# A change to a kernel

A Trainium2 kernel in Tile for eight cores. Each change is traced through the code before it is run; then its result is given, and at the end why.

## The inputs

From the reference program:

~~~python
kernel_name = 'mk_seq_postln_d2_jaxref_r8_9a316b'
~~~

The reference program's inputs, by name, type and shape, before any split over the cores:

~~~text
L0_attn_x: bfloat16 [16, 256, 128]
L0_attn_q_w: bfloat16 [16, 64, 128]
L0_attn_q_b: bfloat16 [16, 1, 64]
L0_attn_k_w: bfloat16 [16, 64, 128]
L0_attn_k_b: bfloat16 [16, 1, 64]
L0_attn_v_w: bfloat16 [16, 64, 128]
L0_attn_v_b: bfloat16 [16, 1, 64]
L0_attn_l_w: bfloat16 [128, 1024]
L0_attn_l_b: bfloat16 [1, 128]
L0_ffn_gate_w: bfloat16 [64, 128]
L0_ffn_gate_bias: bfloat16 [64]
L0_ffn_Wg: bfloat16 [64, 88, 128]
L0_ffn_Wu: bfloat16 [64, 88, 128]
L0_ffn_Wd: bfloat16 [64, 128, 88]
L0_ffn_Sg: bfloat16 [176, 128]
L0_ffn_Su: bfloat16 [176, 128]
L0_ffn_Sd: bfloat16 [128, 176]
L1_attn_wq: bfloat16 [128, 128]
L1_attn_bq: bfloat16 [128]
L1_attn_wk: bfloat16 [128, 128]
L1_attn_bk: bfloat16 [128]
L1_attn_wv: bfloat16 [128, 128]
L1_attn_bv: bfloat16 [128]
L1_attn_wo: bfloat16 [128, 128]
L1_attn_bo: bfloat16 [128]
L1_attn_rot_cos: bfloat16 [512, 4]
L1_attn_rot_sin: bfloat16 [512, 4]
L1_ffn_CB: bfloat16 [128, 128]
L1_ffn_SCB: bfloat16 [128]
L1_ffn_bias: bfloat16 [128]
~~~

## The kernel

This version passes the check below.

~~~python
import contextlib
import numpy as np
import ml_dtypes
import concourse.bass as bass
from concourse import mybir
BF = mybir.dt.bfloat16
F32 = mybir.dt.float32
AF = mybir.ActivationFunctionType
OP = mybir.AluOpType
AX = mybir.AxisListType
def input_shard_spec():
    return {"L0_attn_x": (("core_a", "core_b", "hbm"), None, None)}
def _consts():
    ident = np.eye(128, dtype=np.float32)
    sel = np.zeros((128, 4, 128), np.float32)
    for eg in range(4):
        for p in range(128):
            sel[eg * 16 + p // 8, eg, p] = 1.0
    p = np.arange(128)
    kmask = np.zeros((128, 64), np.float32)
    kmask[:] = (((p % 32) // 8)[:, None] == (np.arange(64) // 16)[None, :])
    vmask = np.zeros((128, 32), np.float32)
    vmask[:] = (((p % 64) // 16)[:, None] == (np.arange(32) // 8)[None, :])
    rep8 = (np.arange(128)[None, :] % 8 == p[:, None]).astype(np.float32)
    return np.concatenate([ident, sel.reshape(128, 512), kmask, vmask, rep8], axis=1)
def kernel(tc, ins, outs):
    nc = tc.nc
    out = outs[0]
    PE, DVE, ACT, POOL, SP = nc.tensor, nc.vector, nc.scalar, nc.gpsimd, nc.sync
    cst_d = nc.inline_tensor(_consts().astype(ml_dtypes.bfloat16), name="cst_bf")
    id32_d = nc.inline_tensor(np.eye(128, dtype=np.float32), name="cst_id32")
    with (
        tc.sbuf_pool(name="w", bufs=1) as W,
        tc.sbuf_pool(name="work", bufs=2) as S,
        tc.psum_pool(name="ps", bufs=4) as PS,
        tc.psum_pool(name="pm", bufs=2) as PM,
        tc.psum_pool(name="pacc", bufs=2) as PA,
        contextlib.ExitStack() as stack,
        tc.manual_schedule(),
    ):
        def wt(shape, name, d=BF):
            return W.tile(shape, d, name=name)
        def mm(name="mm", d=F32):
            return PM.tile([128, 2048 // (4 if d == F32 else 2)], d, name=name, tag="mm")
        def sb(name="s"):
            return PS.tile([128, 512], F32, name=name, tag="s")
        l0 = contextlib.ExitStack()
        W0 = l0.enter_context(tc.sbuf_pool(name="l0", bufs=1))
        def w0(shape, name, d=BF):
            return W0.tile(shape, d, name=name)
        x_d = ins["L0_attn_x"]
        xT = w0([128, 512], "xT")
        wkT = w0([128, 1024], "wkT")
        wqT = w0([128, 1024], "wqT")
        wvT = w0([128, 1024], "wvT")
        kb = wt([128, 8], "kb")
        vb = w0([128, 1024], "vb")
        cst = wt([128, 128 + 512 + 64 + 32 + 128], "cst")
        ident = cst[:, 0:128]
        sel = cst[:, 128:640].rearrange("p (g q) -> p g q", g=4)
        kmask = cst[:, 640:704]
        vmask = cst[:, 704:736]
        rep8 = cst[:, 736:864]
        id32 = wt([128, 128], "id32", F32)
        xtok = wt([128, 4, 128], "xtok")
        def hpd(k):
            return ins[k][:, :, :].rearrange("h p d -> (h p) d")
        def bload(eng, key, n, name, pool=None):
            t = (pool or wt)([128, n], name)
            eng.dma_start(out=t[:], in_=ins[key][:, :].flatten().partition_broadcast(128)
                          if len(ins[key].shape) == 2 else ins[key][:].partition_broadcast(128))
            return t
        wdn = [wt([128, 16, 88], f"wdn{g}") for g in range(4)]
        lwT = w0([128, 8, 128], "lwT")
        gwT = wt([128, 64], "gwT")
        sgT = wt([128, 176], "sgT")
        suT = wt([128, 176], "suT")
        wgT = [wt([128, 128, 11], f"wgT{g}") for g in range(4)]
        wuT = [wt([128, 128, 11], f"wuT{g}") for g in range(4)]
        sdn = wt([128, 176], "sdn")
        def load_wdn(g):
            SP.dma_start(out=wdn[g][:], in_=ins["L0_ffn_Wd"][g * 16:(g + 1) * 16].rearrange("e h i -> h e i"))
        POOL.dma_start(out=kb[:], in_=ins["L0_attn_k_b"][:, :, :].flatten().rearrange("(a q) -> q a", q=128))
        mhalf = wt([128, 2], "mhalf", F32)
        POOL.memset(mhalf[:], -0.5)
        SP.dma_start_transpose(xT[:], x_d[:, :, :].rearrange("b s d -> (b s) d"))
        SP.dma_start_transpose(wkT[:], hpd("L0_attn_k_w"))
        SP.dma_start_transpose(wqT[:], hpd("L0_attn_q_w"))
        SP.dma_start_transpose(wvT[:], hpd("L0_attn_v_w"))
        SP.dma_start(out=vb[:], in_=ins["L0_attn_v_b"][:, :, :].flatten().partition_broadcast(128))
        POOL.dma_start(
            out=xtok[:].rearrange("p (b i) d -> p b (i d)", b=2),
            in_=x_d[:, :, :].rearrange("b (p i) d -> p b (i d)", i=2))
        lb = bload(POOL, "L0_attn_l_b", 128, "lb")
        POOL.dma_start(out=id32[:], in_=id32_d[:, :])
        gb = bload(POOL, "L0_ffn_gate_bias", 64, "gb")
        SP.dma_start(out=cst[:], in_=cst_d[:, :])
        load_wdn(0)
        SP.dma_start_transpose(lwT[:], ins["L0_attn_l_w"][:, :])
        SP.dma_start_transpose(gwT[:], ins["L0_ffn_gate_w"][:, :])
        SP.dma_start_transpose(sgT[:], ins["L0_ffn_Sg"][:, :])
        SP.dma_start_transpose(suT[:], ins["L0_ffn_Su"][:, :])
        SP.dma_start(out=sdn[:], in_=ins["L0_ffn_Sd"][:, :])
        for g in range(4):
            SP.dma_start_transpose(wgT[g][:].rearrange("d p a -> d (p a)"),
                                   ins["L0_ffn_Wg"][g * 16:(g + 1) * 16].rearrange("e i d -> (e i) d"))
            SP.dma_start_transpose(wuT[g][:].rearrange("d p a -> d (p a)"),
                                   ins["L0_ffn_Wu"][g * 16:(g + 1) * 16].rearrange("e i d -> (e i) d"))
            if g < 3:
                load_wdn(g + 1)
        sq = {}
        for k in ("wk", "wq", "wv", "wo"):
            sq[k] = wt([128, 128], k + "T1")
            SP.dma_start_transpose(sq[k][:], ins["L1_attn_" + k][:, :])
        cbT0 = wt([128, 128], "cbT0")
        SP.dma_start_transpose(cbT0[:], ins["L1_ffn_CB"][:, :])
        xr = wt([128, 4, 128], "xr", F32)
        POOL.tensor_tensor(xr[:], xtok[:], lb[:].unsqueeze(1).to_broadcast([128, 4, 128]), op=OP.add)
        dmy = wt([128, 1], "dmy", F32)
        wdT = [wt([128, 11, 128], f"wdT{g}") for g in range(4)]
        sdT = wt([128, 2, 128], "sdT")
        def prep_wd(k):
            tp = mm("wdp", BF)
            if k == 6:
                for s in range(2):
                    PE.transpose(tp[:88, s * 128:(s + 1) * 128], sdn[:, s * 88:(s + 1) * 88], ident)
                DVE.tensor_copy(sdT[:88].rearrange("p s h -> p (s h)"), tp[:88, :256])
                return
            idx = list(range(k * 8, min(k * 8 + 8, 44)))
            for n, t in enumerate(idx):
                g, a = divmod(t, 11)
                PE.transpose(tp[:, n * 128:(n + 1) * 128],
                             wdn[g][:].rearrange("h e i -> h (e i)")[:, a:1408:11], ident)
            n0 = 0
            while n0 < len(idx):
                g, a = divmod(idx[n0], 11)
                n1 = n0
                while n1 < len(idx) and idx[n1] // 11 == g:
                    n1 += 1
                DVE.tensor_copy(wdT[g][:, a:a + n1 - n0, :],
                                tp[:, n0 * 128:n1 * 128].rearrange("p (a h) -> p a h", h=128))
                n0 = n1
        P1 = {}
        def load_l1():
            P1["bo"] = bload(SP, "L1_attn_bo", 128, "bo")
            P1["scb"] = bload(SP, "L1_ffn_SCB", 128, "scb")
            P1["fb"] = bload(SP, "L1_ffn_bias", 128, "fb")
            bvr = P1["bvr"] = wt([128, 64], "bvr")
            r8 = P1["r8"] = wt([8, 34], "r8")
            SP.dma_start(out=r8[:, 0:16], in_=ins["L1_attn_bq"][:].rearrange("(c d) -> d c", d=8))
            SP.dma_start(out=r8[:, 16:32], in_=ins["L1_attn_bk"][:].rearrange("(c d) -> d c", d=8))
            for two in range(2):
                SP.dma_start(out=r8[two:8:2, 32:33], in_=ins["L1_attn_rot_cos"][256].unsqueeze(1))
                SP.dma_start(out=r8[two:8:2, 33:34], in_=ins["L1_attn_rot_sin"][256].unsqueeze(1))
            for half in range(2):
                SP.dma_start(
                    out=bvr[half * 64:(half + 1) * 64, :].rearrange("p (j d) -> p j d", d=8),
                    in_=ins["L1_attn_bv"][:].rearrange("(j c d) -> c j d", c=2, d=8)[half].partition_broadcast(64))
            csd = P1["csd"] = wt([128, 8], "csd")
            SP.dma_start(out=csd[:, 0:4], in_=ins["L1_attn_rot_cos"][256].partition_broadcast(128))
            SP.dma_start(out=csd[:, 4:8], in_=ins["L1_attn_rot_sin"][256].partition_broadcast(128))
        load_l1()
        wks = wt([128, 16, 4, 8], "wks")
        wqs = wt([128, 16, 4, 8], "wqs")
        MB = wt([128, 16, 64], "MB")
        cbT = wt([128, 128], "cbT")
        r8s = wt([128, 34], "r8s", F32)
        bqr = r8s[:, 0:16]
        def prep_l1():
            sq2 = wt([128, 8], "sq2", F32)
            csd = P1["csd"]
            POOL.tensor_tensor(sq2[:], csd[:], csd[:], op=OP.mult)
            c2 = wt([128, 4], "c2", F32)
            POOL.tensor_tensor(c2[:], sq2[:, 0:4], sq2[:, 4:8], op=OP.add)
            kscale = wt([128, 4], "kscale", F32)
            POOL.tensor_scalar(kscale[:], c2[:], float(1.0 / np.sqrt(8.0)), None, op0=OP.mult)
            wk_sc = wt([128, 128], "wk_sc")
            POOL.tensor_tensor(
                wk_sc[:].rearrange("m (c k two) -> m c k two", c=16, two=2),
                sq["wk"][:].rearrange("m (c k two) -> m c k two", c=16, two=2),
                kscale[:].unsqueeze(1).unsqueeze(3).to_broadcast([128, 16, 4, 2]), op=OP.mult)
            POOL.tensor_copy(wks[:], wk_sc[:].rearrange("m (c d) -> m c d", d=8).unsqueeze(2).to_broadcast([128, 16, 4, 8]))
            POOL.tensor_copy(wqs[:], sq["wq"][:].rearrange("m (c d) -> m c d", d=8).unsqueeze(2).to_broadcast([128, 16, 4, 8]))
            r8p = mm("r8p")
            PE.matmul(r8p[:, :34], rep8[:8], P1["r8"][:], start=True, stop=True)
            DVE.tensor_copy(r8s[:], r8p[:, :34])
            cq2 = wt([128, 2], "cq2", F32)
            POOL.tensor_tensor(cq2[:], r8s[:, 32:34], r8s[:, 32:34], op=OP.mult)
            krow = wt([128, 1], "krow", F32)
            POOL.tensor_tensor(krow[:], cq2[:, 0:1], cq2[:, 1:2], op=OP.add)
            bks = wt([128, 16], "bks", F32)
            POOL.tensor_scalar(bks[:], r8s[:, 16:32], krow[:], float(1.0 / np.sqrt(8.0)), op0=OP.mult, op1=OP.mult)
            POOL.tensor_tensor(MB[:], kmask.unsqueeze(1).to_broadcast([128, 16, 64]),
                               bks[:].unsqueeze(2).to_broadcast([128, 16, 64]), op=OP.mult)
            sc127 = wt([128, 128], "sc127", F32)
            POOL.tensor_scalar(sc127[:], P1["scb"][:], 1.0 / 127.0, None, op0=OP.mult)
            POOL.tensor_tensor(cbT[:], cbT0[:], sc127[:], op=OP.mult)
        def layernorm(zp, res, y):
            z = S.tile([128, 2, 128], F32, name="z")
            DVE.tensor_tensor(z[:], zp, res, op=OP.add)
            st = S.tile([128, 2, 6], F32, name="st")
            mv = S.tile([128, 2, 2], F32, name="mv")
            for i in range(2):
                DVE.bn_stats(st[:, i, :], z[:, i, :])
            for i in range(2):
                DVE.bn_aggr(mv[:, i, :], st[:, i, :])
            ve = S.tile([128, 2], F32, name="ve")
            POOL.tensor_scalar(ve[:], mv[:, :, 1], 1e-5, None, op0=OP.add)
            rs = S.tile([128, 2], F32, name="rs")
            POOL.tensor_tensor(rs[:], ve[:], mhalf[:], op=OP.pow)
            for i in range(2):
                DVE.tensor_scalar(y[:, i, :], z[:, i, :], mv[:, i, 0:1], rs[:, i:i + 1],
                                  op0=OP.subtract, op1=OP.mult)
        V = w0([128, 4, 1024], "V")
        qT = w0([128, 8, 512], "qT")
        kT = w0([128, 8, 512], "kT")
        den0 = wt([128, 2, 8, 2, 2], "den0", F32)
        rden0 = wt([128, 2, 8, 2, 2], "rden0", F32)
        ctxT = w0([128, 8, 512], "ctxT")
        x1 = wt([128, 4, 128], "x1", F32)
        x1T = wt([128, 512], "x1T")
        x1Tl = wt([128, 512], "x1Tl")
        def proj_qk(hp):
            kp = mm()
            PE.matmul(kp[:], wkT[:, hp * 128:(hp + 1) * 128], xT[:], start=True, stop=True)
            DVE.tensor_scalar(kT[:, hp, :], kp[:], kb[:, hp:hp + 1], None, op0=OP.add)
            qp = mm()
            PE.matmul(qp[:], wqT[:, hp * 128:(hp + 1) * 128], xT[:], start=True, stop=True)
            if hp < 2 or hp % 2:
                ACT.activation(qT[:, hp, :], qp[:], AF.Copy)
            else:
                DVE.tensor_copy(qT[:, hp, :], qp[:])
        def proj_v(tt, half):
            vp = mm()
            PE.matmul(vp[:], xT[:, tt * 128:(tt + 1) * 128], wvT[:, half * 512:(half + 1) * 512], start=True, stop=True)
            DVE.tensor_tensor(V[:, tt, half * 512:(half + 1) * 512], vp[:], vb[:, half * 512:(half + 1) * 512], op=OP.add)
        def scores(b, hp):
            E = W0.tile([128, 2, 2, 256], BF, name="E", bufs=6)
            sps = [sb("s0"), sb("s1")]
            for kt in range(2):
                for hl in range(2):
                    r = slice(hl * 64, hl * 64 + 64)
                    c0 = b * 256 + kt * 128
                    PE.matmul(sps[hl][:, kt * 256:(kt + 1) * 256], kT[r, hp, c0:c0 + 128],
                              qT[r, hp, b * 256:(b + 1) * 256], start=True, stop=True)
            for hl in range(2):
                for kt in range(2):
                    ACT.activation(E[:, hl, kt, :], sps[hl][:, kt * 256:(kt + 1) * 256], AF.Exp,
                                   scale=0.125, accum_out=den0[:, b, hp, kt, hl:hl + 1])
            return E
        cps = {}
        def scale_v(b, hp):
            DVE.reciprocal(rden0[:, b, hp], den0[:, b, hp])
            vs = W0.tile([128, 2, 2, 64], BF, name="vs", bufs=5)
            POOL.tensor_tensor(
                vs[:], V[:, 2 * b:2 * b + 2, hp * 128:(hp + 1) * 128].rearrange("p k (h e) -> p k h e", h=2),
                rden0[:, b, hp].unsqueeze(3).to_broadcast([128, 2, 2, 64]), op=OP.mult)
            return vs
        def ctx(b, hp, E, vs):
            if hp % 2 == 0:
                cps[b] = PA.tile([128, 512], F32, name="cp", tag="acc")
            cp = cps[b]
            for kt in range(2):
                for hl in range(2):
                    PE.matmul(cp[hl * 64:hl * 64 + 64, (hp % 2) * 256:(hp % 2) * 256 + 256], vs[:, kt, hl, :],
                              E[:, hl, kt, :], start=(kt == 0), stop=(kt == 1))
            if hp % 2 == 1:
                DVE.tensor_copy(ctxT[:, hp - 1:hp + 1, b * 256:(b + 1) * 256],
                                cp[:].rearrange("p (h q) -> p h q", h=2))
        def oproj(b):
            yp = mm("yp")
            for i in range(2):
                for hp in range(8):
                    PE.matmul(yp[:, i * 128:(i + 1) * 128], ctxT[:, hp, b * 256 + i:(b + 1) * 256:2], lwT[:, hp, :],
                              start=(hp == 0), stop=(hp == 7))
            layernorm(yp[:, :256].rearrange("p (i d) -> p i d", i=2), xr[:, 2 * b:2 * b + 2, :], x1[:, 2 * b:2 * b + 2, :])
        def x1_t(b):
            tp = mm("tp")
            for i in range(2):
                PE.transpose(tp[:, i * 128:(i + 1) * 128], x1[:, 2 * b + i, :], id32[:])
            cs = slice(b * 256, (b + 1) * 256)
            ACT.activation(x1T[:, cs], tp[:, :256], AF.Copy)
            DVE.tensor_tensor(x1Tl[:, cs], tp[:, :256], x1T[:, cs], op=OP.subtract)
        def half_tile(n, b):
            R, wg, wu, _ = weights(n)
            gu = sb("gu")
            cs = slice(b * 256, (b + 1) * 256)
            PE.matmul(gu[:R, 0:256], wg, x1T[:, cs], start=True, stop=True)
            PE.matmul(gu[:R, 256:512], wu, x1T[:, cs], start=True, stop=True)
            if b == 0:
                live[n] = (S.tile([128, 512], BF, name="A0", bufs=HALF), S.tile([128, 512], BF, name="U0", bufs=HALF))
            A, U = live[n]
            ACT.activation(A[:R, cs], gu[:R, 0:256], AF.Silu)
            ACT.activation(U[:R, cs], gu[:R, 256:512], AF.Copy)
        tiles = [("s", s) for s in range(2)] + [(g, a) for g in range(4) for a in range(11)]
        NT, EARLY, HALF = len(tiles), 14, 8
        live = {}
        def weights(n):
            g, a = tiles[n]
            if g == "s":
                return 88, sgT[:, a * 88:(a + 1) * 88], suT[:, a * 88:(a + 1) * 88], sdT[:88, a, :]
            return 128, wgT[g][:, :, a], wuT[g][:, :, a], wdT[g][:, a, :]
        steps = [(b, hp) for b in range(2) for hp in range(8)]
        extra = {0: [lambda: proj_v(0, 0), lambda: proj_v(1, 0)],
                 2: [lambda: proj_v(0, 1)], 3: [lambda: proj_v(1, 1)],
                 5: [lambda: proj_v(2, 0)], 6: [lambda: proj_v(3, 0)], 7: [lambda: prep_wd(0)],
                 8: [lambda: proj_v(2, 1), lambda: proj_v(3, 1)], 9: [lambda: prep_wd(1)], 10: [lambda: prep_wd(2)],
                 11: [lambda: prep_wd(3), lambda: prep_wd(6)],
                 12: [lambda: oproj(0)], 13: [lambda: prep_wd(4)], 14: [lambda: x1_t(0), lambda: prep_wd(5)]}
        proj_qk(0)
        proj_qk(1)
        pend, pend2 = [], []
        for n, (b, hp) in enumerate(steps):
            pend.append((b, hp, scores(b, hp)))
            if b == 0 and hp + 2 < 8:
                proj_qk(hp + 2)
            if len(pend) > 1:
                pb, ph, E = pend.pop(0)
                pend2.append((pb, ph, E, scale_v(pb, ph)))
            for f in extra.get(n, []):
                f()
            if len(pend2) > 2:
                ctx(*pend2.pop(0))
        pb, ph, E = pend.pop(0)
        pend2.append((pb, ph, E, scale_v(pb, ph)))
        half_tile(0, 0)
        half_tile(1, 0)
        ctx(*pend2.pop(0))
        half_tile(2, 0)
        ctx(*pend2.pop(0))
        half_tile(3, 0)
        ctx(*pend2.pop(0))
        half_tile(4, 0)
        oproj(1)
        for n in range(5, HALF):
            half_tile(n, 0)
        x1_t(1)
        lg = mm("lg")
        for tt in range(4):
            cs = slice(tt * 128, (tt + 1) * 128)
            PE.matmul(lg[:, tt * 64:(tt + 1) * 64], x1T[:, cs], gwT[:], start=True, stop=False)
            PE.matmul(lg[:, tt * 64:(tt + 1) * 64], x1Tl[:, cs], gwT[:], start=False, stop=True)
        th = wt([128, 256], "th", F32)
        ACT.activation(th[:], lg[:, :256], AF.Tanh, scale=0.5)
        sc = wt([128, 4, 64], "sc", F32)
        DVE.tensor_scalar(sc[:].rearrange("p a e -> p (a e)"), th[:], 0.5, 0.5, op0=OP.mult, op1=OP.add)
        scc = wt([128, 4, 64], "scc", F32)
        DVE.tensor_tensor(scc[:], sc[:], gb[:].unsqueeze(1).to_broadcast([128, 4, 64]), op=OP.add)
        g3 = scc[:].rearrange("p a (g e) -> p (a g) e", e=8)
        hi = wt([128, 32, 4], "hi", F32)
        lo = wt([128, 32, 4], "lo", F32)
        DVE.tensor_tensor(hi[:], g3[:, :, 0:4], g3[:, :, 4:8], op=OP.max)
        DVE.tensor_tensor(lo[:], g3[:, :, 0:4], g3[:, :, 4:8], op=OP.min)
        for n in (2, 1):
            nh = wt([128, 32, n], f"hi{n}", F32)
            nl = wt([128, 32, n], f"lo{n}", F32)
            na = wt([128, 32, n], f"la{n}", F32)
            DVE.tensor_tensor(na[:], hi[:, :, 0:n], hi[:, :, n:2 * n], op=OP.min)
            DVE.tensor_tensor(nl[:], lo[:, :, 0:n], lo[:, :, n:2 * n], op=OP.max)
            DVE.tensor_tensor(nl[:], nl[:], na[:], op=OP.max)
            DVE.tensor_tensor(nh[:], hi[:, :, 0:n], hi[:, :, n:2 * n], op=OP.max)
            hi, lo = nh, nl
        NEG, POS = -1.0e30, 1.0e30
        gsx = wt([128, 4, 12], "gsx", F32)
        POOL.memset(gsx[:], NEG)
        DVE.tensor_tensor(gsx[:, :, 0:8], hi[:].rearrange("p (a g) o -> p a (g o)", a=4),
                          lo[:].rearrange("p (a g) o -> p a (g o)", a=4), op=OP.add)
        g8 = wt([128, 4, 8], "g8", F32)
        grep = wt([128, 4, 12], "grep", F32)
        for tt in range(4):
            DVE.max(g8[:, tt, :], gsx[:, tt, 0:8])
        DVE.memset(g8[:, :, 4:8], NEG)
        for tt in range(4):
            DVE.match_replace(grep[:, tt, :], g8[:, tt, :], gsx[:, tt, :], POS)
        gm = wt([128, 4, 8], "gm", F32)
        DVE.tensor_scalar(gm[:], grep[:, :, 0:8], 1.0e29, None, op0=OP.is_ge)
        msk = wt([128, 4, 64], "msk", F32)
        DVE.tensor_tensor(msk[:].rearrange("p a (g e) -> p (a g) e", e=8), g3,
                          gm[:].rearrange("p a g -> p (a g)").unsqueeze(2).to_broadcast([128, 32, 8]), op=OP.mult)
        e8 = wt([128, 4, 8], "e8", F32)
        rep = wt([128, 4, 64], "rep", F32)
        sw = wt([128, 4, 64], "sw", F32)
        swn = wt([128, 4], "swn", F32)
        for tt in range(4):
            DVE.max(e8[:, tt, :], msk[:, tt, :])
        for tt in range(4):
            DVE.match_replace(rep[:, tt, :], e8[:, tt, :], msk[:, tt, :], POS)
        for tt in range(4):
            DVE.scalar_tensor_tensor(sw[:, tt, :], rep[:, tt, :], 1.0e29, sc[:, tt, :], op0=OP.is_ge, op1=OP.mult,
                                     accum_out=swn[:, tt:tt + 1])
        swe = wt([128, 4], "swe", F32)
        DVE.tensor_scalar(swe[:], swn[:], 1e-20, None, op0=OP.add)
        swr = wt([128, 4], "swr", F32)
        DVE.reciprocal(swr[:], swe[:])
        rw = wt([128, 4, 64], "rw")
        for tt in range(4):
            DVE.tensor_scalar(rw[:, tt, :], sw[:, tt, :], swr[:, tt:tt + 1], 2.5, op0=OP.mult, op1=OP.mult)
        def rw_t():
            rwp = mm("rwp", BF)
            for tt in range(4):
                PE.transpose(rwp[:64, tt * 128:(tt + 1) * 128], rw[:, tt, :], ident)
            DVE.tensor_copy(rwT[:], rwp[:64, :512])
        def rw_bcast(g):
            bp = mm("bp")
            PE.matmul(bp[:], sel[:64, g, :], rwT[:], start=True, stop=True)
            if g % 2:
                ACT.activation(rwb[g][:], bp[:], AF.Copy)
            else:
                DVE.tensor_copy(rwb[g][:], bp[:])
        rwT = wt([64, 512], "rwT")
        rwb = [wt([128, 512], f"rwb{g}") for g in range(4)]
        l0.close()
        late = stack.enter_context(contextlib.ExitStack())
        moe = contextlib.ExitStack()
        every = late.enter_context(tc.sbuf_pool(name="late", bufs=1)).tile([128, 2, 8, 256], BF, name="every")
        M = moe.enter_context(tc.sbuf_pool(name="moe", bufs=1))
        acc = PA.tile([128, 512], F32, name="acc", tag="acc")
        def up_gate(n, by_act):
            R, wg, wu, _ = weights(n)
            pool = mm if n % 3 == 2 and n >= EARLY else sb
            gp, up = pool("gp"), pool("up")
            PE.matmul(gp[:R], wg, x1T[:], start=True, stop=True)
            PE.matmul(up[:R], wu, x1T[:], start=True, stop=True)
            A = M.tile([128, 512], BF, name="A", bufs=EARLY - HALF + 7)
            ACT.activation(A[:R], gp[:R], AF.Silu)
            if by_act:
                U = M.tile([128, 512], BF, name="U", bufs=EARLY - HALF + 6)
                ACT.activation(U[:R], up[:R], AF.Copy)
                up = U
            live[n] = (A, up)
        def gate1(n, eng):
            R = weights(n)[0]
            A, U = live[n]
            g = tiles[n][0]
            if g == "s":
                H = M.tile([128, 512], BF, name="H", bufs=10)
                DVE.tensor_tensor(H[:R], U[:R], A[:R], op=OP.mult)
                live[n] = (H, None)
                return
            B = M.tile([128, 512], BF, name="B", bufs=8)
            if eng is POOL:
                POOL.tensor_tensor(B[:], U[:], rwb[g][:], op=OP.mult)
                live[n] = (B, A[:])
            else:
                DVE.tensor_tensor(B[:], U[:], A[:], op=OP.mult)
                live[n] = (B, rwb[g][:])
        def gate2(n):
            B, other = live[n]
            if other is not None:
                H = M.tile([128, 512], BF, name="H", bufs=10)
                DVE.tensor_tensor(H[:], B[:], other, op=OP.mult)
                live[n] = (H, None)
            ready.append(n)
        order, ready = [], []
        def down(n):
            R, _, _, wd = weights(n)
            H, _ = live.pop(n)
            for tt in range(4):
                PE.matmul(acc[:, tt * 128:(tt + 1) * 128], H[:R, tt * 128:(tt + 1) * 128], wd,
                          start=(len(order) == 0 and tt == 0), stop=(len(order) == NT - 1 and tt == 3))
            order.append(n)
        for n in range(HALF):
            half_tile(n, 1)
        for n in range(HALF, EARLY - 1):
            up_gate(n, True)
        rw_t()
        rw_bcast(0)
        up_gate(EARLY - 1, True)
        for g in range(1, 4):
            rw_bcast(g)
        gate1(0, DVE)
        gate1(1, DVE)
        back = list(range(2, EARLY))
        ready += [0, 1]
        fast, slow, prev = [], [], None
        for n in range(EARLY, NT + 1):
            if n < NT:
                up_gate(n, n % 2 == 0)
                if n % 2 == 0:
                    gate1(n, POOL)
            while len(ready) > 2:
                down(ready.pop(0))
            if prev is not None and prev % 2:
                gate1(prev, DVE)
            if back and n % 5 in (0, 2):
                m = back.pop(0)
                gate1(m, DVE)
                fast.append(m)
            if fast:
                gate2(fast.pop(0))
            if prev is not None:
                if prev % 2:
                    fast.append(prev)
                    if slow:
                        gate2(slow.pop(0))
                else:
                    slow.append(prev)
            prev = n
            if n == EARLY + 8:
                prep_l1()
        rest = fast + slow
        for m in back:
            gate1(m, DVE)
            if rest:
                gate2(rest.pop(0))
            rest.append(m)
            while len(ready) > 2:
                down(ready.pop(0))
        for m in rest:
            gate2(m)
        for m in ready:
            down(m)
        ACT.activation(dmy[:], mhalf[:, 0:1], AF.Exp)
        moe.close()
        x2 = wt([128, 4, 128], "x2")
        x2r = wt([128, 4, 128], "x2r", F32)
        x2T = wt([128, 2, 256], "x2T")
        Kb = wt([128, 2, 16, 64], "Kb")
        Qm = wt([128, 2, 16, 4, 16], "Qm")
        Qa = wt([128, 2, 16, 2, 16], "Qa")
        Qs = wt([128, 2, 16, 16], "Qs")
        Qf = wt([128, 2, 2, 16, 8], "Qf")
        Vn = wt([128, 8, 64], "Vn")
        Vb = wt([128, 8, 8, 32], "Vb")
        mine = wt([128, 2, 256], "mine")
        wv_e = sq["wv"][:].rearrange("m (j c d) -> m c j d", c=2, d=8)
        kmb = kmask.unsqueeze(1).to_broadcast([128, 8, 64])
        bo, fb, bvr = P1["bo"], P1["fb"], P1["bvr"]
        def l1_norm(b):
            bs = slice(2 * b, 2 * b + 2)
            layernorm(acc[:, b * 256:(b + 1) * 256].rearrange("p (i d) -> p i d", i=2), x1[:, bs, :], x2[:, bs, :])
            POOL.tensor_tensor(x2r[:, bs, :], x2[:, bs, :], bo[:].unsqueeze(1).to_broadcast([128, 2, 128]), op=OP.add)
            tp = mm("tp2", BF)
            for i in range(2):
                PE.transpose(tp[:, i * 128:(i + 1) * 128], x2[:, 2 * b + i, :], ident)
            DVE.tensor_copy(x2T[:, b, :].rearrange("d (p i) -> d i p", i=2),
                            tp[:, :256].rearrange("d (i p) -> d i p", i=2))
        def l1_proj(b, wsrc, half, dst):
            kp = mm("kp")
            for c8 in range(8):
                c = half * 8 + c8
                for g in range(4):
                    PE.matmul(kp[g * 32:(g + 1) * 32, c8 * 64:(c8 + 1) * 64],
                              wsrc[:, c].rearrange("m h d -> m (h d)"),
                              x2T[:, b, g * 64:(g + 1) * 64], start=True, stop=True)
            DVE.tensor_tensor(dst[:, b, half * 8:half * 8 + 8].rearrange("r c h t -> r c (h t)")
                              if len(dst.shape) == 5 else dst[:, b, half * 8:half * 8 + 8],
                              kp[:].rearrange("r (c t) -> r c t", c=8), kmb, op=OP.mult)
        def l1_k(b, half):
            l1_proj(b, wks, half, Kb)
            cs = slice(half * 8, half * 8 + 8)
            DVE.tensor_tensor(Kb[:, b, cs], Kb[:, b, cs], MB[:, cs], op=OP.add)
        def l1_q(b, half):
            l1_proj(b, wqs, half, Qm)
        def l1_qfin(b):
            DVE.tensor_tensor(Qa[:, b].rearrange("r c h t -> r c (h t)"),
                              Qm[:, b, :, 0:2].rearrange("r c h t -> r c (h t)"),
                              Qm[:, b, :, 2:4].rearrange("r c h t -> r c (h t)"), op=OP.add)
            DVE.tensor_tensor(Qs[:, b], Qa[:, b, :, 0], Qa[:, b, :, 1], op=OP.add)
            DVE.tensor_tensor(Qf[:, b].rearrange("r i t c -> r c i t"),
                              Qs[:, b].rearrange("r (c i) t -> r c i t", i=2),
                              bqr.rearrange("r (c i) -> r c i", i=2).unsqueeze(3).to_broadcast([128, 8, 2, 16]),
                              op=OP.add)
        def l1_v(b):
            vp = mm("vp1")
            for g in range(4):
                for c2i in range(2):
                    PE.matmul(vp[c2i * 64:(c2i + 1) * 64, g * 64:(g + 1) * 64],
                              x2T[:, b, g * 64:(g + 1) * 64], wv_e[:, c2i], start=True, stop=True)
            DVE.tensor_tensor(Vn[:, b * 4:b * 4 + 4], vp[:, :256].rearrange("p (a f) -> p a f", a=4),
                              bvr[:].unsqueeze(1).to_broadcast([128, 4, 64]), op=OP.add)
            for a in range(b * 4, b * 4 + 4):
                POOL.tensor_tensor(Vb[:, a].rearrange("p j (h d) -> p j h d", d=8),
                                  Vn[:, a].rearrange("p (j d) -> p j d", d=8).unsqueeze(2).to_broadcast([128, 8, 4, 8]),
                                  vmask.rearrange("p (h d) -> p h d", d=8).unsqueeze(1).to_broadcast([128, 8, 4, 8]),
                                  op=OP.mult)
        def l1_scores(b, jp):
            E1 = S.tile([128, 4, 512], BF, name="E1", bufs=3)
            sps = [sb(f"l1s{g}") for g in range(4)]
            for j2 in range(2):
                j = jp * 2 + j2
                for g in range(4):
                    r = slice(g * 32, (g + 1) * 32)
                    PE.matmul(sps[g][:, j2 * 256:(j2 + 1) * 256],
                              Kb[r, b, 2 * j:2 * j + 2, :].rearrange("r c t -> r (c t)"),
                              Qf[r, b].rearrange("r i t c -> r (i t c)"), start=True, stop=True,
                              tile_position=(g * 32, 0))
            for g in range(4):
                ACT.activation(E1[:, g, :], sps[g][:], AF.Exp)
            return E1
        nds = {}
        def l1_pv(b, jp, E1):
            if jp == 0:
                nds[b] = PA.tile([128, 512], F32, name="nd", tag="acc")
            nd = nds[b]
            for j2 in range(2):
                j = jp * 2 + j2
                for wi in range(2):
                    for g in range(4):
                        r = slice(g * 32, (g + 1) * 32)
                        PE.matmul(nd[r, wi * 256:(wi + 1) * 256],
                                  Vb[:, b * 4 + g, j, :] if wi == 0 else vmask,
                                  E1[:, g, j2 * 256:(j2 + 1) * 256],
                                  start=(j == 0 and wi == 0), stop=(j == 7 and wi == 1),
                                  tile_position=(0, g * 32))
        def l1_out(b):
            bs = slice(2 * b, 2 * b + 2)
            nd = nds[b]
            rd = S.tile([128, 256], F32, name="rd")
            DVE.reciprocal(rd[:], nd[:, 256:512])
            oT = S.tile([128, 256], BF, name="oT")
            DVE.tensor_tensor(oT[:], nd[:, 0:256], rd[:], op=OP.mult)
            yp = mm("yp1")
            for i in range(2):
                PE.matmul(yp[:, i * 128:(i + 1) * 128], oT[:, i * 128:(i + 1) * 128], sq["wo"][:], start=True, stop=True)
            x3 = S.tile([128, 2, 128], BF, name="x3")
            layernorm(yp[:, :256].rearrange("p (i d) -> p i d", i=2), x2r[:, bs, :], x3)
            x3r = S.tile([128, 2, 128], F32, name="x3r")
            POOL.tensor_tensor(x3r[:], x3[:], fb[:].unsqueeze(1).to_broadcast([128, 2, 128]), op=OP.add)
            tp = mm("tp3", BF)
            for i in range(2):
                PE.transpose(tp[:, i * 128:(i + 1) * 128], x3[:, i, :], ident)
            x3T = S.tile([128, 2, 128], BF, name="x3T")
            DVE.tensor_copy(x3T[:].rearrange("d i p -> d (i p)"), tp[:, :256])
            fp = mm("fp")
            for i in range(2):
                PE.matmul(fp[:, i * 128:(i + 1) * 128], x3T[:, i, :], cbT[:], start=True, stop=True)
            layernorm(fp[:, :256].rearrange("p (i d) -> p i d", i=2), x3r[:], mine[:, b].rearrange("p (i d) -> p i d", i=2))
        def prep(b):
            return [lambda: l1_norm(b), lambda: l1_k(b, 0), lambda: l1_q(b, 0), lambda: l1_q(b, 1),
                    lambda: l1_qfin(b), lambda: l1_k(b, 1), lambda: l1_v(b)]
        with tc.collective(replica_groups=[list(range(8))], shared_outs=[every[:]], sems=2) as cc:
            def send(b):
                cc.remote_dma_broadcast_einops(every[:, b], mine[:, b], remote_sem=cc.sems[b],
                                               repeat="R p f -> S p R f")
            for f in prep(0)[:5]:
                f()
            Es = {(0, 0): l1_scores(0, 0)}
            for f in prep(0)[5:]:
                f()
            p1 = prep(1)
            seq = [(b, jp) for b in range(2) for jp in range(4)]
            for n, (b, jp) in enumerate(seq):
                if n + 1 < 8:
                    Es[seq[n + 1]] = l1_scores(*seq[n + 1])
                l1_pv(b, jp, Es.pop((b, jp)))
                for f in (p1[0:2], p1[2:5], p1[5:7])[n] if n < 3 else []:
                    f()
                if n == 4:
                    l1_out(0)
                    send(0)
            l1_out(1)
            send(1)
            for b in range(2):
                cc.wait_inc(cc.sems[b], 16, acquire=[every[:, b]])
        for b in range(2):
            SP.dma_start(
                out=out[:, :, :].rearrange("(r b) (p i) d -> b p r (i d)", b=2, i=2)[b], in_=every[:, b])
~~~

## The check

Each version is built for the chip and then run in the instruction-level simulator with its race detector on. The run must end, and the outputs must be finite and agree with the reference within bounds. A version can fail by a data race, a semaphore race, a deadlock, NaN or inf, wrong values, a read of memory that it has not written, or a refusal by the build. The simulator fills memory that was never written with NaN and refuses most reads of bytes that still belong to an earlier tile. Tile gives a tile its slot at its first write; tiles of one tag take their slots in the order in which the code first writes them, while other ready work may be reordered; a deadlock over slots is found when the kernel is built.

## Change 1, to the kernel above

~~~diff
--- before.py
+++ after.py
@@ -335,6 +335,7 @@
         for n in range(5, HALF):
             half_tile(n, 0)
         x1_t(1)
+        prep_l1()
         lg = mm("lg")
         for tt in range(4):
             cs = slice(tt * 128, (tt + 1) * 128)
@@ -484,8 +485,12 @@
                 gate1(prev, DVE)
             if back and n % 5 in (0, 2):
                 m = back.pop(0)
-                gate1(m, DVE)
-                fast.append(m)
+                if n % 5:
+                    gate1(m, DVE)
+                    fast.append(m)
+                else:
+                    gate1(m, POOL)
+                    slow.append(m)
             if fast:
                 gate2(fast.pop(0))
             if prev is not None:
@@ -496,8 +501,6 @@
                 else:
                     slow.append(prev)
             prev = n
-            if n == EARLY + 8:
-                prep_l1()
         rest = fast + slow
         for m in back:
             gate1(m, DVE)
~~~

### Trace

1. Diff, in order.
 - Hunk 1 adds `prep_l1()` after `x1_t(1)`. It touches tag `mm` (`r8p`), `r8s`, `wks`, `wqs`, `MB`, `cbT` and small `W` tiles.
 - Hunk 2: a `back` tile popped at n%5==0 goes through `gate1(m, POOL)` and joins `slow`; at n%5==2 it stays on DVE and `fast`. It touches tags `B` (8 slots), `A` (13) and `H` (10).
 - Hunk 3 drops the call at n == EARLY + 8.

2. Are the inputs of `prep_l1` written before its new place? `csd`, `r8` and `scb` come from `load_l1()`, and `sq`, `cbT0` and `cst` from DMAs issued above. The first reader of the outputs is `l1_proj`, far below. Tile derives the waits from these accesses.

3. Does `r8p` disturb `mm` (2 slots)? `tp` of `x1_t(1)` is released by the ACT copy and the DVE subtract already written, and `r8p` by `DVE.tensor_copy(r8s[:], r8p[:, :34])`. `lg` follows. No release lies behind its own waiter.

4. Space: the `prep_l1` tiles take about 5.4 KB. With `l0` open the rough sum is W 102 KB, S 38 KB and l0 59 KB, near 199,000 bytes against about 212,800. It fits.

5. May POOL read the operands of `gate1(m, POOL)`? For m = 2..7, U is an `S` tile; for 8..13 `up_gate(n, True)` copied it into `U` in `M`. `rwb` is SBUF. No PSUM operand reaches POOL, and `live[n] = (B, A[:])` gives `gate2` the factor still missing, so the product is right.

6. Does `B` still fit in 8 slots? A slot is taken in `gate1` and freed by `gate2`, a DVE instruction. Pops from `back` fall at n = 15, 17, 20, 22, 25, 27, 30, 32, 35, 37, 40, 42; m = 2, 4, 6, 8, 10, 12 are the POOL ones. `slow` gains one entry per two trips plus one per five, but loses only one per two trips, in `if slow: gate2(slow.pop(0))`. It grows.

7. First trips, B live at trip end: n=14 {14}; n=15 {14,2}; n=16 takes 16 and 15, then `gate2(2)`, leaving {14,16,15}; n=17 {14,16,3}; n=18 {16,18,17}; n=20 {18,20,19,4}, slow=[18,4].

8. Middle trips:
 - n=25: {20,22,24,6}, slow=[20,22,6,24].
 - n=30: peak 7, ends {24,26,28,30,29,8}, slow=[24,26,28,8].
 - n=32: B32, B31, B9 reach 8, then `gate2(9)` and `gate2(24)` leave {26,28,8,30,32,31}.
 - n=34: ends {28,8,30,32,34,33}.
 - n=35: B10 taken, `gate2(33)`: {28,8,30,32,34,10}, slow=[28,8,30,32,10,34].
 - n=36: B36, B35 reach 8; `gate2(28)` leaves 7; slow=[8,30,32,10,34].
 - n=37: B11 reaches 8; `gate2(35)` leaves {8,30,32,34,10,36,11}; slow=[8,30,32,10,34,36], fast=[11].

9. n=38: `gate1(n, POOL)` takes B38, the eighth. Next `gate1(prev, DVE)` for 37 needs a ninth. Every one of the eight is freed only by a `gate2` written later: `gate2(11)` in the same trip, then `gate2(8)`. These are DVE instructions behind the waiting one, and the Trainium skill's PSUM page calls the VectorE queue strict FIFO. Under `tc.manual_schedule()` the written order is taken as the queue order, so the wait closes on itself.

10. Could the old schedule have had the same overrun? There all `back` tiles went to `fast`, drained every trip, with production 0.9 against 1, and `slow` held one or two. The old count stayed below 8, so the growth belongs to hunk 2.

11. `A` (13 slots): live A at its peak so far is 12, at n=32 (8..13, 24, 26, 28, 30, 31, 32); at n=38 it is 10. `A` is not the first to run out. `H` is drained by `while len(ready) > 2`, so at most a few are live.

12. Weighing: the moved preparation is ordered and fits, and the POOL operands are legal. The certain fault is the ninth `B` at n=38. The one reservation is that a scheduler free to lift `gate2(11)` over `gate1(37)` would escape; the manual schedule speaks against that. The forecast is a slot deadlock found at build.

Verdict before the run: it deadlocks (chance of passing: 14 in 100).

### Result

The version deadlocked.

~~~text
concourse.bass_interp.DeadlockException: Deadlock detected!
Tile B_1413 (needed by I-1414, InstTensorTensor from kernel.py::446) is waiting for a slot of tag 'B' (without tag= or offset=, a tile's tag is its name) of pool 'moe' (bufs=8); all of that tag's slots are held by B_1273, B_1281, B_1305, B_1343, B_1363, B_1375, B_1395, B_1407.
If the tiles on a line above must be live at the same time, raise bufs= for their tag or give some of them another tag.
Core 0, ins I-1416, InstTensorTensor from kernel.py::452 deadlocked waiting for instruction I-1414, InstTensorTensor from kernel.py::446 to start in instruction I-1416
Core 0, ins I-1418, InstTensorTensor from kernel.py::452 deadlocked waiting for instruction I-1416, InstTensorTensor from kernel.py::452 to start in instruction I-1418
Core 0, ins I-1434, InstTensorTensor from kernel.py::452 deadlocked waiting for instruction I-1414, InstTensorTensor from kernel.py::446 to complete in instruction I-1434
Core 0, ins I-1434, InstTensorTensor from kernel.py::452 deadlocked waiting for instruction I-1418, InstTensorTensor from kernel.py::452 to start in instruction I-1434
Core 0, ins I-1444, InstTensorTensor from kernel.py::443 deadlocked waiting for instruction I-1414, InstTensorTensor from kernel.py::446 to start in instruction I-1444
Core 0, ins I-1445, InstMatmult from kernel.py::460 deadlocked waiting for instruction I-1416, InstTensorTensor from kernel.py::452 to complete in instruction I-1445
Core 0, ins I-1446, InstMatmult from kernel.py::460 deadlocked waiting for instruction I-1416, InstTensorTensor from kernel.py::452 to complete in instruction I-1446
Core 0, ins I-1446, InstMatmult from kernel.py::460 deadlocked waiting for instruction I-1445, InstMatmult from kernel.py::460 to start in instruction I-1446
Core 0, ins I-1447, InstMatmult from kernel.py::460
~~~

## Trying a fix

Step 9 found it: `B_1413`, wanted by I-1414 at line 446, is tile 37's DVE product, and the eight listed tiles are step 9's holders. As step 6 shows, `slow` outgrows its drain; each added POOL entry needs a matching `gate2`, placed before its `gate1`.

~~~diff
--- before.py
+++ after.py
@@ -490,4 +490,6 @@
                     fast.append(m)
                 else:
+                    if slow:
+                        gate2(slow.pop(0))
                     gate1(m, POOL)
                     slow.append(m)
~~~

Each POOL pop from n=20 on first retires the oldest `slow` entry. Recounted, `B` peaks at five of 8, at n=18 and n=22, and the pattern repeats every ten trips; n=38 now needs five. `A` stays near ten of 13, and `ready` adds at most three `H` tiles per trip to the two kept. Space is unchanged. The remaining risk is a fault of the early `prep_l1()` that the deadlock hid, though its inputs and `mm` slots look ordered. Chance of passing: 91 in 100.

The patched version passed the check.

The run confirms that the slot deadlock is gone and that the moved `prep_l1()` passes; the patched version was not run on a chip. The patch cures the backlog and keeps the whole change, giving up some slack between POOL's products and DVE's `gate2`. "each added POOL entry needs a matching `gate2`, placed before its `gate1`" overstates: at n=15 `slow` is empty, so tile 2 gets none, and after `gate1` the peak would also be five.

## Why change 1 failed

The rule that decides the case: a tile waits for a free slot of its tag, and under `tc.manual_schedule()` the wait cannot end when all of that tag's slots are held and every release stands behind the waiting instruction on its own engine. Before the change, every `back` tile went to `fast`, which loses an entry on each trip that finds one, and `slow` gained and lost one entry per two trips, so neither list built up a backlog.

On a chip. The build stops while the instructions are being ordered, so no program exists and nothing reaches a chip.

The trace in hindsight. The forecast was right, by the true cause. Step 9 decided it, on the counts of steps 6 to 8, which hold.

Step 10 is false in "`slow` held one or two". In the old loop `slow` gained an even `prev` at odd n and lost it on the next trip, so it held none or one. Its conclusion stands.

Step 9 assumed that written order is queue order; the message settles that doubt, since I-1416 waits for I-1414 to start. The reservation in step 12 is settled too. The patched version bears out the trace's view that the moved `prep_l1()` is ordered and fits.

To carry over. When a change routes extra tiles into a deferred list whose release runs at a fixed rate, compare entries gained and released per trip, and count the live slots of the tag up to the trip where the backlog peaks.
